# A change to a kernel

A Trainium2 kernel in raw Bass. Each change is traced through the code before it is run; then its result is given, and at the end why.

## The inputs

From the reference program:

~~~python
kernel_name = 'mk_conv_seq_d4_conv_nchw512_r4_7381de'
~~~

The reference program's inputs, by name, type and shape:

~~~text
x: float32 [16, 128, 16, 16]
L0_conv_w1: float32 [16, 256]
L0_conv_b1: float32 [16]
L0_conv_w2: float32 [128, 16]
L0_conv_b2: float32 [128]
L1_conv_reduce_w: float32 [64, 128]
L1_conv_reduce_b: float32 [64]
L1_conv_dw_w: float32 [64, 1, 3, 3]
L1_conv_dw_b: float32 [64]
L1_conv_bn_gamma: float32 [64]
L1_conv_bn_beta: float32 [64]
L1_conv_bn_mean: float32 [64]
L1_conv_bn_var: float32 [64]
L1_conv_gate_w1: float32 [8, 64]
L1_conv_gate_b1: float32 [8]
L1_conv_gate_w2: float32 [64, 8]
L1_conv_gate_b2: float32 [64]
L1_conv_temperature: float32 [8, 1, 1]
L1_conv_post_w: float32 [128, 128]
L1_conv_post_b: float32 [128]
L2_conv_gamma: float32 [128]
L2_conv_beta: float32 [128]
L2_conv_w_qkv: float32 [384, 128]
L2_conv_b_qkv: float32 [384]
L2_conv_w_proj: float32 [128, 128]
L2_conv_b_proj: float32 [128]
L3_conv_Wq: float32 [128, 128, 3, 3]
L3_conv_Wk: float32 [128, 128, 3, 3]
L3_conv_Wv: float32 [128, 128, 3, 3]
L3_conv_Wc: float32 [128, 128, 3, 3]
L3_conv_gamma: float32 [128]
L3_conv_beta: float32 [128]
~~~

## The kernel

This version passes the check below. Parts that the changes do not touch are left out, as marked.

~~~python
from contextlib import ExitStack
import numpy as np
import concourse.bass as bass
from concourse import mybir
N, C, H, W = 16, 128, 16, 16
HW = H * W
PAIRS = N // 2
PX = 2 * HW
P = 128
CH = HW // P
HID0 = 2 * C // 16
MID = C // 2
HID1 = MID // 8
HEADS = 8
DH = C // HEADS
SLOT = 32
QUADS = HEADS * SLOT // P
TAPS = 9
PW = W + 2
GC = C // 32
GPX = P // N
BATCH = 4
BATCHES = HW // GPX // BATCH
L2_SCALE = DH ** -0.5
L3_SCALE = float(1.0 / np.sqrt(np.float32(C)))
FAR = -1e30
STAGE = {1: 0, 3: 1, 4: 2, 5: 3, 6: 4, 7: 5, 9: 6, 10: 7, 11: 8, 13: 9, 14: 10, 15: 11, 16: 12, 17: 13, 18: 14,
         20: 15, 21: 16}
STAGES = 17
SLOTS = 3 * HEADS
TAPS_IN = [0, 0, 0, 1, 2, 2, 2, 2, 3, 1, 1, 1, 1, 1, 1, 0, 3, 1, 1, 1, 1, 1, 1, 0]
CONV_OUT = {7: 0, 14: 1, 22: 2}
LAG = 2
OUT_SLOT = 2 * HEADS + LAG
F32 = mybir.dt.float32
F32R = mybir.dt.float32r
ALU = mybir.AluOpType
ACT = mybir.ActivationFunctionType
X = mybir.AxisListType.X
SMALL = [("ident", P), ("lo_rows", 1), ("hi_rows", 1), ("one_row", 1), ("sign_b", 1),
         ("w1x", HID0), ("w1o", HID0), ("w2", C), ("b1", 1), ("b2", 1),
         ("reduce_w", MID), ("reduce_b", 1), ("dw", TAPS), ("dw_b", 1), ("bn_gamma", 1), ("bn_beta", 1),
         ("bn_mean", 1), ("bn_var", 1), ("gb1", 1), ("gb2", 1), ("bq", QUADS), ("bv", 1), ("bproj", 1),
         ("wproj", C),
         ("gw1", 2 * HID1), ("gw2", P), ("fwd", CH * 2 * P), ("mask1", P), ("mask3", P), ("group", P),
         ("mean_all", P), ("inv_aa", HW), ("inv_bb", HW), ("inv_ab", HW), ("even_a", HW), ("even_b", HW),
         ("temp", 1), ("post1", C), ("post2", C), ("post_b", 1), ("combine", 2 * SLOT),
         ("gn_gamma", 1), ("gn_beta", 1), ("wq", QUADS * P), ("wk", QUADS * P),
         ("bk", QUADS), ("wv", C), ("ln_gamma", 1), ("ln_beta", 1)]
AT, _o = {}, 0
for _n, _w in SMALL:
    AT[_n] = (_o, _o + _w)
    _o += _w
SMALL_W = _o
FIRST_W = AT["gw1"][0]
def program(nc, x, small, convs, out):
    with ExitStack() as ctx:
        def sb(name, shape, dt=F32):
            return ctx.enter_context(nc.sbuf_tensor(name, shape, dt))
        def sem(name):
            return ctx.enter_context(nc.semaphore(name))
        cst = sb("cst", [P, SMALL_W])
        def c(name, rows=P, r0=0):
            a, b = AT[name]
            return cst[r0:r0 + rows, a:b]
        w_stage = sb("w_stage", [P, TAPS * C])
        w_hi = sb("w_hi", [P, 3, TAPS, C], F32R)
        w_lo = sb("w_lo", [P, 3, TAPS, C], F32R)
        neg_b2 = sb("neg_b2", [P, 1])
        neg_gb2 = sb("neg_gb2", [P, 1])
        bn_scale = sb("bn_scale", [P, 1])
        bn_shift = sb("bn_shift", [P, 1])
        bn_tmp = sb("bn_tmp", [P, 2])
        bq_lo = sb("bq_lo", [P, QUADS])
        proj_bias = sb("proj_bias", [P, 1])
# ... lines 76 to 165 left out
        w3 = qk[:, :, :, :].rearrange("p s q x -> p (s q x)")
        w3_hi, w3_lo = w3[:, 0:TAPS * C], w3[:, TAPS * C:2 * TAPS * C]
        virt = qkv3[0]
        act3 = qkv3[1]
# ... lines 170 to 179 left out
        bank = [ctx.enter_context(nc.psum_tensor(f"bank{n}", [P, 512], F32)) for n in range(8)]
        FRONT = (0, 1)
        S_BANK = 2
        ST_BANK = (3, 4)
        O_BANK = (5, 6)
        H_BANK = (S_BANK, FRONT[1])
        CONV = 7
        def s_bank(n):
            if n < HEADS:
                return O_BANK[n % 2]
            return O_BANK[1] if n < HEADS + HEADS // 2 + LAG and n % 2 else S_BANK
        def s_before(n):
            return max([k + 1 for k in range(n) if s_bank(k) == s_bank(n)], default=0)
# ... lines 193 to 199 left out
        o0_done, o0_scaled, diff0_done, sum_x_done = sem("o0_done"), sem("o0_scaled"), sem("diff0_done"), sem("sum_x_done")
        hid0_done, hid0_relu, z0_done, z0_exp = sem("hid0_done"), sem("hid0_relu"), sem("z0_done"), sem("z0_exp")
        z0_chain, x1_done = sem("z0_chain"), sem("x1_done")
        red_done, red_copied, dw_tap, xr_done, n2_done = sem("red_done"), sem("red_copied"), sem("dw_tap"), sem("xr_done"), sem("n2_done")
        n2m_done, rn_done, xh_done = sem("n2m_done"), sem("rn_done"), sem("xh_done")
        hid1_done, hid1_relu, z1_done, z1_exp, z1_chain = sem("hid1_done"), sem("hid1_relu"), sem("z1_done"), sem("z1_exp"), sem("z1_chain")
        xht_done, xht_copied, dft_done, ab_copied = sem("xht_done"), sem("xht_copied"), sem("dft_done"), sem("ab_copied")
        b_signed_done, squares_done = sem("b_signed_done"), sem("squares_done")
        dot1_done, even_done, filt_done = sem("dot1_done"), sem("even_done"), sem("filt_done")
        logit1_done, nmax1_done, att1_exp, att1_chain = sem("logit1_done"), sem("nmax1_done"), sem("att1_exp"), sem("att1_chain")
        even_copied, filt_scaled, patt_done, patt_copied = sem("even_copied"), sem("filt_scaled"), sem("patt_done"), sem("patt_copied")
        y1_done, x2_done = sem("y1_done"), sem("x2_done")
        gn_chain, gsum_done, gvar_done, grstd_done, xn_done = sem("gn_chain"), sem("gsum_done"), sem("gvar_done"), sem("grstd_done"), sem("xn_done")
        qk_done, v_done, qk_high, qk_low, v_copied = sem("qk_done"), sem("v_done"), sem("qk_high"), sem("qk_low"), sem("v_copied")
        k_rows, v_high, p_split = sem("k_rows"), sem("v_high"), sem("p_split")
        s_done, s_max, maxt_done, maxt_copied = sem("s_done"), sem("s_max"), sem("maxt_done"), sem("maxt_copied")
        st_done, st_exp, pv_done, den_done, h_scaled = sem("st_done"), sem("st_exp"), sem("pv_done"), sem("den_done"), sem("h_scaled")
        o2_copied, ot_done, x2_res_done = sem("o2_copied"), sem("ot_done"), sem("x2_res_done")
        ht_done, ht_copied, proj_done, x3_done = sem("ht_done"), sem("ht_copied"), sem("proj_done"), sem("x3_done")
        x3_kept = sem("x3_kept")
        pad_hi_done, pad_lo_done, conv_done, conv_copied = sem("pad_hi_done"), sem("pad_lo_done"), sem("conv_done"), sem("conv_copied")
        dot3_done, v3t_done, logit3_done, nmax3_done = sem("dot3_done"), sem("v3t_done"), sem("logit3_done"), sem("nmax3_done")
        att3_exp, att3_inv_done, att3_scaled, att3t_done = sem("att3_exp"), sem("att3_inv_done"), sem("att3_scaled"), sem("att3t_done")
        att3t_copied, v3t_copied, virt_done, virt_copied = sem("att3t_copied"), sem("v3t_copied"), sem("virt_done"), sem("virt_copied")
        ln_chain, tot3_done, var3_done, rstd3_done, ln_ready = sem("ln_chain"), sem("tot3_done"), sem("var3_done"), sem("rstd3_done"), sem("ln_ready")
        act3_done, last_hi, last_lo, last_conv = sem("act3_done"), sem("last_hi"), sem("last_lo"), sem("last_conv")
        y_done, y_stored = sem("y_done"), sem("y_stored")
        def tiled(t):
            return t[:, :].rearrange("p (t n x) -> p n t x", n=N, x=GPX)
        def halves(t):
            return t[:, :, :].rearrange("p m (e k) -> p m e k", e=2)
        def after(eng, s, value):
            if not (isinstance(value, int) and value <= 0):
                eng.wait_ge(s, value)
        x_d = x.rearrange("n c h w -> c n (h w)")
        out_d = out.rearrange("n c h w -> c n (h w)")
        block = ctx.enter_context(nc.Block())
        @block.sync
        def _(sp):
            sp.dma_start(x_in[:, :, :], x_d[:, 0:2, :]).then_inc(x_loaded, 16)
            sp.dma_start(cst[:, 0:FIRST_W], small[:, 0:FIRST_W]).then_inc(cst_loaded, 16)
            sp.dma_start(cst[:, FIRST_W:], small[:, FIRST_W:]).then_inc(cst2_loaded, 16)
            for k in range(4):
                if k:
                    sp.wait_ge(w_split, k)
                sp.dma_start(w_stage[:, :], convs[:, k * TAPS * C:(k + 1) * TAPS * C]).then_inc(wst_loaded, 16)
            with sp.Fori(1, PAIRS) as i:
                sp.wait_ge(xt_done, i)
                sp.wait_ge(o0_done, i)
                sp.wait_ge(sum_x_done, i)
                sp.wait_ge(diff0_done, i)
                sp.dma_start(x_in[:, :, :], x_d[:, bass.ds(2 * i, 2), :]).then_inc(x_loaded, 16)
            with sp.Fori(0, PAIRS) as i:
                sp.wait_ge(y_done, i + 1)
                sp.dma_start(out_d[:, bass.ds(2 * i, 2), :], y[:, bass.ds(i * PX, PX)]
                             .rearrange("p (m x) -> p m x", m=2)).then_inc(y_stored, 16)
            sp.wait_ge(y_stored, 16 * PAIRS)
        @block.gpsimd
        def _(pool):
            pool.memset(pow_half[:, :], -0.5).then_inc(pool_set, 1)
            pool.memset(red[:, :, :], 0.0).then_inc(pool_set, 1)
            pool.memset(pads[:, :, :, :, :].bitcast(F32), 0.0).then_inc(pool_set, 1)
            pool.memset(nmax2[:, :, :, :, :], 0.0).then_inc(pool_set, 1)
            pool.memset(v_t[:, :, :, :, :].bitcast(F32), 0.0).then_inc(pool_set, 1)
            pool.wait_ge(vec_pre, 1)
            pool.wait_ge(pool_set, 1)
            pool.tensor_tensor(bn_tmp[:, 1:2], bn_tmp[:, 0:1], pow_half[:, 0:1], ALU.pow).then_inc(bn_pow, 1)
            def split_weights(k, hi, lo):
                pool.wait_ge(wst_loaded, 16 * (k + 1))
                pool.tensor_copy(hi, w_stage[:, :]).then_inc(w_split_hi, 1)
                pool.wait_ge(w_split_hi, k + 1)
                pool.tensor_tensor(lo, w_stage[:, :], hi.bitcast(F32), ALU.subtract).then_inc(w_split, 1)
            def parts(k):
                return [t[:, k, :, :].rearrange("p t c -> p (t c)") for t in (w_hi, w_lo)]
            def stage(k, i):
                if k == 3:
                    pool.wait_ge(o0_scaled, 2 * i + 2)
                    pool.wait_ge(x_loaded, 16 * i + 16)
                    pool.tensor_tensor(diff0[:, :, :], x_in[:, :, :], o0[:, :, :], ALU.subtract).then_inc(diff0_done, 1)
                if k == 8:
                    pool.wait_ge(n2m_done, i + 1)
                    pool.tensor_tensor(rn[:, :], n2m[:, :], pow_half[:, 0:1], ALU.pow).then_inc(rn_done, 1)
                if k == 11:
                    pool.wait_ge(ab_copied, i + 1)
                    pool.tensor_tensor(b_signed[:, :], ab[:, 1, :], c("sign_b").to_broadcast([P, P]),
                                       ALU.mult).then_inc(b_signed_done, 1)
                    pool.tensor_tensor(ab_sq[:, :, :], ab[:, :, :], ab[:, :, :], ALU.mult).then_inc(squares_done, 1)
                    pool.tensor_tensor(a_times_b[:, :], ab[:, 0, :], ab[:, 1, :], ALU.mult).then_inc(squares_done, 1)
                if k == 16:
                    pool.wait_ge(gvar_done, i + 1)
                    pool.tensor_tensor(grstd[:, :], gvar[:, :], pow_half[:, 0:2], ALU.pow).then_inc(grstd_done, 1)
            def residual(i):
                pool.wait_ge(x2_done, 2 * i + 2)
                after(pool, x3_done, 2 * i)
                pool.tensor_tensor(x2_res[:, :, :].rearrange("p m x -> p (m x)"),
                                   x2[:, :, :].rearrange("p m x -> p (m x)"),
                                   proj_bias[:, :].to_broadcast([P, PX]), ALU.add).then_inc(x2_res_done, 1)
            def keep(j):
                pool.wait_ge(pad_hi_done, 2 * j + 2)
                pool.tensor_copy(x3[:, bass.ds(j * PX, PX)],
                                 x3_pair[:, :, :].rearrange("p m x -> p (m x)")).then_inc(x3_kept, 1)
            def prob_low(j, n):
                pool.wait_ge(st_exp, 2 * HEADS * j + n + 1)
                if n >= 3:
                    pool.wait_ge(pv_done, 2 * HEADS * j + n - 2)
                pool.tensor_tensor(p_lo[:, n % 3, :, :], prob[:, n % 2, :, :], p_hi[:, n % 3, :, :].bitcast(F32),
                                   ALU.subtract).then_inc(p_split, 1)
            def slots(j, i=None, cj=None):
                before = not (isinstance(j, int) and j == 0)
                residual(j)
                for s in range(SLOTS):
                    if s == 3 and before:
                        keep(j - 1)
                    if s in (0, 4) and cj is None:
                        split_weights(1 + s // 4, *parts(1 + s // 4))
                    if s >= HEADS:
                        prob_low(j, s - HEADS)
                    if s in STAGE and i is not None:
                        stage(STAGE[s], i)
            pool.wait_ge(pool_set, 5)
# ... lines 320 to 326 left out
            slots(0, 1)
            with pool.Fori(2, PAIRS) as i:
                slots(i - 1, i, i - 2)
            slots(PAIRS - 1, None, PAIRS - 2)
            keep(PAIRS - 1)
            pool.wait_ge(pv_done, 2 * HEADS * PAIRS)
            pool.memset(v_flat.bitcast(F32), 0.0).then_inc(pool_set, 1)
            split_weights(3, w3_hi, w3_lo)
# ... lines 335 to 337 left out
        def _(act):
            def conv_copy(i, w):
                act.wait_ge(conv_done, 3 * i + w + 1)
                act.activation(tiled(qkv3[w])[:, bass.ds(2 * i, 2), :, :],
                               bank[CONV][:, :].rearrange("p (m t x) -> p m t x", m=2, x=GPX),
                               ACT.Copy).then_inc(conv_copied, 1)
            def stage(k, i):
                if k == 1:
                    act.wait_ge(e_min_done, i + 1)
                    for m in range(2):
                        act.activation(att0[:, m, :], bank[1][:, m * C:(m + 1) * C], ACT.Exp, bias=e_min[:, m:m + 1],
                                       scale=-1.0, accum_out=att0_sum[:, m:m + 1]).then_inc(att0_exp, 1)
                if k == 2:
                    act.wait_ge(att0t_done, i + 1)
                    act.activation(att0_t[:, :, :], bank[0][:, 0:2 * C], ACT.Copy).then_inc(att0t_copied, 1)
                if k == 3:
                    act.wait_ge(o0_done, i + 1)
                    act.wait_ge(att0_inv_done, i + 1)
                    after(act, x1_done, 2 * i)
                    for m in range(2):
                        act.activation(o0[:, m, :], bank[1][:, m * HW:(m + 1) * HW], ACT.Identity,
                                       scale=att0_inv[:, m:m + 1], accum_out=sum_o0[:, m:m + 1]).then_inc(o0_scaled, 1)
                if k == 4:
                    act.wait_ge(hid0_done, i + 1)
                    act.activation(hid0[:, :], bank[0][0:HID0, 0:2], ACT.Relu, bias=c("b1", HID0),
                                   scale=1.0 / HW).then_inc(hid0_relu, 1)
                if k == 5:
                    act.wait_ge(z0_done, i + 1)
                    act.activation(z0[:, :], bank[1][:, 0:2], ACT.Exp, bias=neg_b2[:, :], scale=-1.0).then_inc(z0_exp, 1)
                if k == 6:
                    act.wait_ge(red_done, i + 1)
                    act.activation(red[:, 1:H + 1, 1:W + 1], bank[0][:, 0:HW].rearrange("p (h w) -> p h w", w=W),
                                   ACT.Identity, bias=c("reduce_b")).then_inc(red_copied, 1)
                if k == 8:
                    act.wait_ge(dw_tap, TAPS * i + TAPS)
                    act.activation(xr[:, :], even[:, :], ACT.Relu, bias=bn_shift[:, :],
                                   scale=bn_scale[:, :], accum_out=sum_xr[:, :]).then_inc(xr_done, 1)
                    act.wait_ge(xr_done, i + 1)
                    act.activation(sq_junk[:, :], xr[:, :], ACT.Square, accum_out=n2[:, :]).then_inc(n2_done, 1)
                if k == 9:
                    act.wait_ge(hid1_done, i + 1)
                    act.activation(hid1[:, :], bank[1][0:2 * HID1, 0:1], ACT.Relu, bias=c("gb1", 2 * HID1),
                                   scale=1.0 / HW).then_inc(hid1_relu, 1)
                if k == 10:
                    act.wait_ge(z1_done, i + 1)
                    act.activation(z1[:, :], bank[0][:, 0:1], ACT.Exp, bias=neg_gb2[:, :], scale=-1.0).then_inc(z1_exp, 1)
                if k == 11:
                    act.wait_ge(dft_done, i + 1)
                    act.activation(ab[:, :, :], bank[0][:, 0:2 * P], ACT.Copy).then_inc(ab_copied, 1)
                if k == 12:
                    act.wait_ge(even_done, i + 1)
                    act.activation(even[:, :], bank[0][:, 0:HW], ACT.Copy).then_inc(even_copied, 1)
                    act.wait_ge(nmax1_done, i + 1)
                    act.activation(att1[:, :], logit1[:, :], ACT.Exp, bias=nmax1[:, :],
                                   accum_out=att1_sum[:, :]).then_inc(att1_exp, 1)
                if k == 13:
                    act.wait_ge(filt_done, i + 1)
                    act.wait_ge(z1_chain, 3 * i + 3)
                    act.activation(filt[:, :], bank[1][:, 0:HW], ACT.Identity, scale=fscale[:, :]).then_inc(filt_scaled, 1)
            def o2_copy(j, m, half):
                act.wait_ge(pv_done, 2 * HEADS * j + HEADS * m + HEADS // 2 * (half + 1))
                after(act, ot_done, 2 * j + m)
                act.activation(o2[:, QUADS * half:QUADS * (half + 1), :].rearrange("p q x -> p (q x)"),
                               bank[O_BANK[half]][:, :], ACT.Copy).then_inc(o2_copied, 1)
            def h_copy(j, m):
                act.wait_ge(ht_done, 2 * j + m + 1)
                act.activation(h_c[:, m, :], bank[H_BANK[m]][:, 0:HW], ACT.Copy).then_inc(ht_copied, 1)
            def qk_high_parts(i, what):
                for q in range(QUADS):
                    if what == "q":
                        act.wait_ge(qk_done, 4 * i + q + 1)
                        act.activation(q_hm[:, q, :], bank[FRONT[q]][:, :], ACT.Identity, bias=bq_lo[:, q:q + 1],
                                       scale=c("lo_rows")).then_inc(qk_high, 1)
                    else:
                        act.wait_ge(qk_done, 4 * i + QUADS + q + 1)
                        act.activation(k_hi[:, q, :], bank[ST_BANK[q]][:, :], ACT.Identity,
                                       bias=c("bk")[:, q:q + 1]).then_inc(qk_high, 1)
            def slots(j, i=None, cj=None):
                for s in range(SLOTS):
                    n = s - HEADS
                    if s == 1 and not (isinstance(j, int) and j == 0):
                        h_copy(j - 1, 1)
                    if n >= 0:
                        scores = bank[ST_BANK[n % 2]][:, :]
                        act.wait_ge(st_done, 2 * HEADS * j + n + 1)
                        if n >= 3:
                            act.wait_ge(pv_done, 2 * HEADS * j + n - 2)
                        act.activation(p_hi[:, n % 3, :, :], scores, ACT.Exp, scale=L2_SCALE)
                        if n >= 2:
                            act.wait_ge(p_split, 2 * HEADS * j + n - 1)
                        act.activation(prob[:, n % 2, :, :], scores, ACT.Exp, scale=L2_SCALE).then_inc(st_exp, 1)
                    if n == HEADS // 2 + LAG - 1 or n == HEADS + HEADS // 2 + LAG - 1:
                        o2_copy(j, n // HEADS, 0)
                    if n == HEADS + LAG - 1:
                        o2_copy(j, 0, 1)
                    if s == OUT_SLOT + 1:
                        h_copy(j, 0)
                    if s in CONV_OUT and cj is not None:
                        conv_copy(cj, CONV_OUT[s])
                    if s in STAGE and i is not None:
                        stage(STAGE[s], i)
                if i is not None:
                    qk_high_parts(i, "q")
                o2_copy(j, 1, 1)
                if i is not None:
                    qk_high_parts(i, "k")
            act.wait_ge(vec_set, 5)
            act.wait_ge(cst_loaded, 16)
            act.wait_ge(pool_set, 7)
            for k in range(STAGES):
                stage(k, 0)
            qk_high_parts(0, "q")
            qk_high_parts(0, "k")
            slots(0, 1)
            with act.Fori(2, PAIRS) as i:
                slots(i - 1, i, i - 2)
            slots(PAIRS - 1, None, PAIRS - 2)
            h_copy(PAIRS - 1, 1)
            for w in range(3):
                conv_copy(PAIRS - 1, w)
            for b in range(BATCHES + 1):
                if b < BATCHES:
                    act.wait_ge(nmax3_done, b + 1)
                    if b >= 2:
                        act.wait_ge(att3_scaled, b - 1)
                    for g in range(BATCH):
                        act.activation(att3[b % 2][:, g * P:(g + 1) * P], logit3[b % 2][:, g * P:(g + 1) * P], ACT.Exp,
                                       bias=nmax3[:, b % 2, g:g + 1],
                                       accum_out=att3_sum[:, b % 2, g:g + 1]).then_inc(att3_exp, 1)
                    act.wait_ge(v3t_done, b + 1)
                    if b >= 2:
                        act.wait_ge(virt_done, b - 1)
                    act.activation(v3_t[:, b % 2, :, :], bank[2 + b % 2][:, :], ACT.Copy).then_inc(v3t_copied, 1)
                if b >= 1:
                    act.wait_ge(att3t_done, b)
                    act.activation(att3_t[(b - 1) % 2], bank[4 + (b - 1) % 2][:, :], ACT.Copy).then_inc(att3t_copied, 1)
            act.wait_ge(ln_ready, 1)
            with act.Fori(0, N) as n:
                act.activation(act3[:, bass.ds(n * HW, HW)].rearrange("p (t x) -> p t x", x=GPX),
                               tiled(virt)[:, bass.ds(n, 1), :, :], ACT.Relu, bias=lb[:, bass.ds(n, 1)],
                               scale=la[:, bass.ds(n, 1)]).then_inc(act3_done, 1)
        @block.vector
        def _(dve):
            dve.memset(ones_r[:, :].bitcast(F32), 1.0).then_inc(vec_set, 1)
            dve.wait_ge(cst_loaded, 16)
            dve.tensor_scalar(bn_tmp[:, 0:1], c("bn_var"), 1e-5, None, ALU.add).then_inc(vec_pre, 1)
            dve.tensor_scalar(neg_b2[:, :], c("b2"), -1.0, None, ALU.mult).then_inc(vec_set, 1)
            dve.tensor_scalar(neg_gb2[:, :], c("gb2"), -1.0, None, ALU.mult).then_inc(vec_set, 1)
            dve.tensor_scalar(bq_lo[:, :], c("bq"), c("lo_rows"), None, ALU.mult).then_inc(vec_set, 1)
            dve.tensor_tensor(bn_shift[:, :], c("dw_b"), c("bn_mean"), ALU.subtract).then_inc(vec_pre, 1)
            dve.wait_ge(bn_pow, 1)
            dve.tensor_tensor(bn_scale[:, :], bn_tmp[:, 1:2], c("bn_gamma"), ALU.mult).then_inc(vec_pre, 1)
            dve.wait_ge(vec_pre, 3)
            dve.scalar_tensor_tensor(bn_shift[:, :], bn_shift[:, :], bn_scale[:, :], c("bn_beta"),
                                     ALU.mult, ALU.add).then_inc(vec_set, 1)
            dve.wait_ge(bias_mm, 1)
            dve.tensor_tensor(proj_bias[:, :], bank[CONV][:, 0:1], c("bproj"), ALU.add).then_inc(vec_set, 1)
            dve.wait_ge(vec_set, 6)
            dve.wait_ge(pool_set, 7)
            def stage(k, i):
                if k == 0:
# ... lines 499 to 519 left out
                if k in (6, 7, 8):
                    dve.wait_ge(red_copied, i + 1)
                    for t in range(3 * (k - 6), 3 * (k - 5)):
                        tap = red[:, t // 3:t // 3 + H, t % 3:t % 3 + W]
                        wt = c("dw")[:, t:t + 1]
                        if t == 0:
                            dve.tensor_scalar(dwa, tap, wt, None, ALU.mult).then_inc(dw_tap, 1)
                        else:
                            dve.wait_ge(dw_tap, TAPS * i + t)
                            dve.scalar_tensor_tensor(dwa, tap, wt, dwa, ALU.mult,
                                                     ALU.add).then_inc(dw_tap, 1)
# ... lines 531 to 547 left out
                if k == 12:
                    if isinstance(i, int) and i == 0:
                        dve.wait_ge(cst2_loaded, 16)
                    dve.wait_ge(dot1_done, i + 1)
# ... lines 552 to 598 left out
            def qk_low_parts(i, what):
                for q in range(QUADS):
                    if what == "q":
                        dve.wait_ge(qk_high, 4 * i + q + 1)
                        dve.scalar_tensor_tensor(q_hl[:, q, :], bank[FRONT[q]][:, :], c("bq")[:, q:q + 1],
                                                 q_hm[:, q, :].bitcast(F32), ALU.add, ALU.subtract).then_inc(qk_low, 1)
                    else:
                        dve.wait_ge(qk_high, 4 * i + QUADS + q + 1)
                        dve.scalar_tensor_tensor(k_lo[:, q, :], bank[ST_BANK[q]][:, :], c("bk")[:, q:q + 1],
                                                 k_hi[:, q, :].bitcast(F32), ALU.add, ALU.subtract).then_inc(qk_low, 1)
            def values(i):
                dve.wait_ge(v_done, i + 1)
                for m in range(2):
                    v = bank[S_BANK][:, m * HW:(m + 1) * HW].rearrange("p (n a d) -> p n a d", a=2, d=DH)
                    v_m = v_t[:, m, :, :, :].rearrange("p k t (a e z) -> p (k t) a e z", a=3, e=2)
                    v_h, v_l = [v_m[:, :, 0:3:2, e, 0:DH] for e in range(2)]
                    dve.tensor_copy(v_h, v).then_inc(v_high, 1)
                    dve.wait_ge(v_high, 2 * i + m + 1)
                    dve.tensor_tensor(v_l, v, v_h.bitcast(F32), ALU.subtract).then_inc(v_copied, 1)
                for q in range(QUADS):
                    dve.wait_ge(qk_low, 4 * i + QUADS + q + 1)
                    dve.tensor_scalar(k_lo[:, q, :], k_lo[:, q, :].bitcast(F32), c("hi_rows"), c("one_row"),
                                      ALU.mult, ALU.add).then_inc(k_rows, 1)
            def join_max(j, m):
                dve.wait_ge(maxt_done, 2 * j + m + 1)
                if m:
                    dve.wait_ge(st_done, 2 * HEADS * j + HEADS)
                dve.scalar_tensor_tensor(q_max[:, :, :], q_hl[:, :, m * HW:(m + 1) * HW].bitcast(F32), c("hi_rows"),
                                         bank[ST_BANK[1]][:, :].rearrange("p (q x) -> p q x", q=QUADS),
                                         ALU.mult, ALU.add).then_inc(maxt_copied, 1)
            def row_max(j, n):
                m, h = n // HEADS, n % HEADS
                dve.wait_ge(s_done, 2 * HEADS * j + n + 1)
                col = SLOT * (h % 4) + DH
                dve.tensor_reduce(nmax2[:, m, :, h // 4, col:col + 1],
                                  bank[s_bank(n)][:, :].rearrange("p (k s) -> p k s", k=CH), X, ALU.max,
                                  negate=True).then_inc(s_max, 1)
            def normalise(j, m):
                out_h = bank[S_BANK][:, :].rearrange("p (n w) -> p n w", w=SLOT)
                dve.wait_ge(ot_done, 2 * j + m + 1)
                dve.reciprocal(den2[:, :, :].rearrange("p k h -> p (k h)"), out_h[:, :, DH]).then_inc(den_done, 1)
                dve.wait_ge(den_done, 2 * j + m + 1)
                dve.tensor_tensor(h_t[:, :, :].rearrange("p k (h d) -> p (k h) d", d=DH), out_h[:, :, 0:DH],
                                  den2[:, :, :].rearrange("p k h -> p (k h)").unsqueeze(2)
                                  .to_broadcast([P, CH * HEADS, DH]), ALU.mult).then_inc(h_scaled, 1)
            def add_x2(j, m):
                dve.wait_ge(proj_done, 2 * j + m + 1)
                dve.wait_ge(x2_res_done, j + 1)
                after(dve, x3_kept, j)
                dve.tensor_tensor(x3_pair[:, m, :], bank[H_BANK[m]][:, HW:2 * HW], x2_res[:, m, :],
                                  ALU.add).then_inc(x3_done, 1)
            def pad(j, m):
                after(dve, conv_done, 3 * j)
                dve.wait_ge(x3_done, 2 * j + m + 1)
                x3_m = x3_pair[:, m, :].rearrange("p (h w) -> p h w", w=W)
                hi, lo = [t[0][:, m, 1:H + 1, 1:W + 1] for t in (pad_hi, pad_lo)]
                dve.tensor_copy(hi, x3_m).then_inc(pad_hi_done, 1)
                dve.wait_ge(pad_hi_done, 2 * j + m + 1)
                dve.tensor_tensor(lo, x3_m, hi.bitcast(F32), ALU.subtract).then_inc(pad_lo_done, 1)
            def slots(j, i=None):
                for s in range(SLOTS):
                    if s in (HEADS, 2 * HEADS):
                        join_max(j, s // HEADS - 1)
                    if s == 2 and not (isinstance(j, int) and j == 0):
                        add_x2(j - 1, 1)
                        pad(j - 1, 1)
                    if s < 2 * HEADS:
                        row_max(j, s)
                    if s == 3:
                        qk_low_parts(j, "k")
                    if s == 5:
                        values(j)
                    if s == OUT_SLOT:
                        normalise(j, 0)
                    if s == OUT_SLOT + 2:
                        add_x2(j, 0)
                    if s in STAGE and i is not None:
                        stage(STAGE[s], i)
                if i is not None:
                    qk_low_parts(i, "q")
                pad(j, 0)
                normalise(j, 1)
            for k in range(STAGES):
                stage(k, 0)
            qk_low_parts(0, "q")
            slots(0, 1)
            with dve.Fori(2, PAIRS) as i:
                slots(i - 1, i)
            slots(PAIRS - 1)
            add_x2(PAIRS - 1, 1)
            pad(PAIRS - 1, 1)
            mask = c("mask3").unsqueeze(1).to_broadcast([P, BATCH, P])
            for b in range(BATCHES + 2):
                if b < BATCHES:
                    dve.wait_ge(dot3_done, b + 1)
                    if b >= 2:
                        dve.wait_ge(att3_exp, BATCH * (b - 1))
                    logits = logit3[b % 2].rearrange("p (g x) -> p g x", g=BATCH)
                    dve.scalar_tensor_tensor(logits, bank[b % 2][:, :].rearrange("p (g x) -> p g x", g=BATCH),
                                             L3_SCALE, mask, ALU.mult, ALU.add).then_inc(logit3_done, 1)
                    dve.wait_ge(logit3_done, b + 1)
                    dve.tensor_reduce(nmax3[:, b % 2, :], logits, X, ALU.max, negate=True).then_inc(nmax3_done, 1)
                a = b - 1
                if 0 <= a < BATCHES:
                    dve.wait_ge(att3_exp, BATCH * (a + 1))
                    after(dve, att3_scaled, a)
                    dve.reciprocal(att3_inv[:, :], att3_sum[:, a % 2, :]).then_inc(att3_inv_done, 1)
                    dve.wait_ge(att3_inv_done, a + 1)
                    if a >= 2:
                        dve.wait_ge(att3t_done, a - 1)
                    dve.tensor_tensor(att3_n[a % 2].rearrange("p (g x) -> p g x", g=BATCH),
                                      att3[a % 2].rearrange("p (g x) -> p g x", g=BATCH),
                                      att3_inv[:, :].unsqueeze(2).to_broadcast([P, BATCH, P]),
                                      ALU.mult).then_inc(att3_scaled, 1)
                a = b - 2
                if a >= 0:
                    dve.wait_ge(virt_done, a + 1)
                    dve.tensor_copy(virt[:, a * BATCH * P:(a + 1) * BATCH * P], bank[6 + a % 2][:, :]).then_inc(virt_copied, 1)
            dve.wait_ge(virt_copied, BATCHES)
            for n in range(N):
                dve.bn_stats(stats3[:, n, :], tiled(virt)[:, n, :, :]).then_inc(ln_chain, 1)
            k = N
            dve.wait_ge(ln_chain, k)
            dve.tensor_tensor(msq3[:, :, :], halves(stats3)[:, :, :, 1], halves(stats3)[:, :, :, 1],
                              ALU.mult).then_inc(ln_chain, 1)
            dve.wait_ge(ln_chain, k + 1)
            dve.scalar_tensor_tensor(halves(stats3)[:, :, :, 2], halves(stats3)[:, :, :, 2], 2.0 / HW,
                                     msq3[:, :, :], ALU.mult, ALU.add).then_inc(ln_chain, 1)
            dve.wait_ge(tot3_done, 1)
            dve.tensor_copy(tmv3[:, :, :].rearrange("p n k -> p (n k)"), bank[0][:, 0:2 * N]).then_inc(ln_chain, 1)
            dve.wait_ge(ln_chain, k + 3)
            dve.tensor_tensor(tm3[:, :], tmv3[:, :, 0], tmv3[:, :, 0], ALU.mult).then_inc(ln_chain, 1)
            dve.wait_ge(ln_chain, k + 4)
# ... lines 732 to 740 left out
            def split_act(i, s):
                dve.wait_ge(act3_done, 4 * i + 2 * s + 2)
                after(dve, last_conv, 2 * i + s - 1)
                r = act3[:, bass.ds((2 * i + s) * PX, PX)].rearrange("p (m h w) -> p m h w", m=2, w=W)
                for m in range(2):
                    dve.tensor_copy(pad_hi[s][:, m, 1:H + 1, 1:W + 1], r[:, m, :, :]).then_inc(last_hi, 1)
                dve.wait_ge(last_hi, 4 * i + 2 * s + 2)
                for m in range(2):
                    ins = dve.tensor_tensor(pad_lo[s][:, m, 1:H + 1, 1:W + 1], r[:, m, :, :],
                                            pad_hi[s][:, m, 1:H + 1, 1:W + 1].bitcast(F32), ALU.subtract)
                ins.then_inc(last_lo, 1)
            def add_residual(i, s):
                dve.wait_ge(last_conv, 2 * i + s + 1)
                dve.tensor_tensor(y[:, bass.ds((2 * i + s) * PX, PX)], bank[s][:, :],
                                  x3[:, bass.ds((2 * i + s) * PX, PX)], ALU.add).then_inc(y_done, 1)
            def last_round(i):
                split_act(i, 0)
                if not (isinstance(i, int) and i == 0):
                    add_residual(i - 1, 1)
                split_act(i, 1)
                add_residual(i, 0)
            dve.wait_ge(x3_kept, PAIRS)
            dve.wait_ge(conv_done, 3 * PAIRS)
            dve.wait_ge(pool_set, 8)
            last_round(0)
            with dve.Fori(1, PAIRS // 2) as i:
                last_round(i)
            add_residual(PAIRS // 2 - 1, 1)
        @block.tensor
        def _(pe):
            mm, tr = pe.matmul, pe.transpose
            ident = c("ident")
            def conv_taps(w, slot, dst, t0, t1, s=None):
                if w < 3:
                    hi, lo = w_hi[:, w, :, :], w_lo[:, w, :, :]
                else:
                    hi, lo = [a.rearrange("p (t c) -> p t c", t=TAPS) for a in (w3_hi, w3_lo)]
                last = None
                for t in range(t0, t1):
                    r = [p[slot][:, :, t // 3:t // 3 + H, t % 3:t % 3 + W] for p in (pad_hi, pad_lo)]
                    mm(dst, hi[:, t, :], r[0], start=(t == 0), stop=False)
                    mm(dst, hi[:, t, :], r[1], start=False, stop=False)
                    last = mm(dst, lo[:, t, :], r[0], start=False, stop=(t == TAPS - 1))
                if s is not None and t1 == TAPS:
                    last.then_inc(s, 1)
            def stage(k, i):
# ... lines 787 to 826 left out
                if k == 9:
                    if isinstance(i, int) and i == 0:
                        pe.wait_ge(cst2_loaded, 16)
                    pe.wait_ge(xr_done, i + 1)
# ... lines 831 to 876 left out
            def project(i, what):
                xn_all = xn[:, :, :].rearrange("p m x -> p (m x)")
                if what == "q":
                    pe.wait_ge(xn_done, 5 * i + 5)
                if what == "k":
                    after(pe, st_exp, 2 * HEADS * i)
                if what in "qk":
                    for q in range(QUADS):
                        dst = bank[(FRONT if what == "q" else ST_BANK)[q]][:, :]
                        mm(dst, c("w" + what)[:, q * P:(q + 1) * P], xn_all, start=True, stop=True).then_inc(qk_done, 1)
                if what == "v":
                    after(pe, h_scaled, 2 * i)
                    for m in range(2):
                        for k in range(CH):
                            o = (m * CH + k) * C
                            ins = mm(bank[S_BANK][:, o:o + C], xn[:, m, k * P:(k + 1) * P], c("wv"), start=True, stop=True)
                    ins.then_inc(v_done, 1)
            def scores(j, n):
# ... lines 895 to 901 left out
                elif s_bank(n) == S_BANK:
                    pe.wait_ge(v_copied, 2 * j + 2)
                else:
                    after(pe, o2_copied, 4 * j)
                for k in range(CH):
# ... lines 907 to 925 left out
            def maxima_t(j, m):
                pe.wait_ge(s_max, 2 * HEADS * j + HEADS * (m + 1))
                if m:
                    pe.wait_ge(st_exp, 2 * HEADS * j + HEADS)
                else:
                    pe.wait_ge(qk_low, 4 * j + 2 * QUADS)
                for q in range(QUADS):
                    for k in range(CH):
                        o = q * HW + k * P
                        ins = tr(bank[ST_BANK[1]][:, o:o + P], nmax2[:, m, k, q, :], ident)
                ins.then_inc(maxt_done, 1)
            def values(j, n):
                m, h = n // HEADS, n % HEADS
                pe.wait_ge(p_split, 2 * HEADS * j + n + 1)
                if n == 0:
                    pe.wait_ge(v_copied, 2 * j + 2)
                if h % 4 == 0:
                    after(pe, o2_copied, 4 * j + 2 * m + h // 4 - 1)
                if n == HEADS // 2:
                    pe.wait_ge(s_max, 2 * HEADS * j + HEADS + HEADS // 2 + LAG)
                t, a = h // 2, h % 2
                dst = bank[O_BANK[t // 2]][:, t % 2 * HW:(t % 2 + 1) * HW]
                for k in range(CH):
                    v = v_t[:, m, k, t, a * 2 * SLOT:a * 2 * SLOT + P]
                    mm(dst, v, p_hi[:, n % 3, k, :], start=(a == 0 and k == 0), stop=False)
                    ins = mm(dst, v, p_lo[:, n % 3, k, :], start=False, stop=(a == 1 and k == CH - 1))
                ins.then_inc(pv_done, 1)
            def result_t(j, m):
                pe.wait_ge(o2_copied, 4 * j + 2 * m + 2)
                if m:
                    pe.wait_ge(x3_done, 2 * j + 1)
                else:
                    pe.wait_ge(s_max, 2 * HEADS * (j + 1))
                for k in range(CH):
                    for t in range(2 * QUADS):
                        o = k * HW + t * 2 * SLOT
                        ins = mm(bank[S_BANK][:, o:o + 2 * SLOT], o2[:, t, k * P:(k + 1) * P], c("combine"),
                                 start=True, stop=True)
                ins.then_inc(ot_done, 1)
            def heads_t(j, m):
                pe.wait_ge(h_scaled, 2 * j + m + 1)
                for k in range(CH):
                    ins = tr(bank[H_BANK[m]][:, k * P:(k + 1) * P], h_t[:, k, :], ident)
                ins.then_inc(ht_done, 1)
            def project_out(j, m):
                pe.wait_ge(ht_copied, 2 * j + m + 1)
                mm(bank[H_BANK[m]][:, HW:2 * HW], c("wproj"), h_c[:, m, :], start=True, stop=True).then_inc(proj_done, 1)
            def convolve(j, t0, t1):
                for t in range(t0, t1):
                    if t == 0:
                        pe.wait_ge(pad_lo_done, 2 * j + 2)
                    elif t % TAPS == 0:
                        pe.wait_ge(conv_copied, 3 * j + t // TAPS)
                    conv_taps(t // TAPS, 0, bank[CONV][:, :], t % TAPS, t % TAPS + 1, conv_done)
            def slots(j, i=None, cj=None):
                before = not (isinstance(j, int) and j == 0)
                for s in range(SLOTS):
                    n = s - HEADS
                    if n in (0, HEADS):
                        maxima_t(j, n // HEADS)
                    if n >= 0 and n % HEADS:
                        scores_t(j, n)
                    if n < HEADS:
                        scores(j, s)
                    if s == 1:
                        project(j, "v")
                    if s == 1 and before:
                        heads_t(j - 1, 1)
                    if s == 2 and before:
                        project_out(j - 1, 1)
                    if cj is not None:
                        convolve(cj, sum(TAPS_IN[:s]), sum(TAPS_IN[:s + 1]))
                    if n >= LAG:
                        values(j, n - LAG)
                    if s == OUT_SLOT:
                        result_t(j, 0)
                    if s == OUT_SLOT + 1:
                        heads_t(j, 0)
                    if s == OUT_SLOT + 2:
                        project_out(j, 0)
                    if s in STAGE and i is not None:
                        stage(STAGE[s], i)
                    if n in (0, HEADS):
                        scores_t(j, n)
                values(j, 2 * HEADS - 2)
                if i is not None:
                    project(i, "q")
                values(j, 2 * HEADS - 1)
                if i is not None:
                    project(i, "k")
                result_t(j, 1)
                if cj is not None:
                    pe.wait_ge(conv_copied, 3 * cj + 3)
            pe.wait_ge(cst_loaded, 16)
            mm(bank[CONV][:, 0:1], c("wproj"), c("bv"), start=True, stop=True).then_inc(bias_mm, 1)
            pe.wait_ge(vec_set, 6)
            for k in range(STAGES):
                stage(k, 0)
            for what in "qk":
                project(0, what)
            slots(0, 1)
            pe.wait_ge(w_split, 3)
            with pe.Fori(2, PAIRS) as i:
                slots(i - 1, i, i - 2)
            slots(PAIRS - 1, None, PAIRS - 2)
            heads_t(PAIRS - 1, 1)
            project_out(PAIRS - 1, 1)
            convolve(PAIRS - 1, 0, 3 * TAPS)
            pe.wait_ge(conv_copied, 3 * PAIRS)
            pe.wait_ge(x3_done, 2 * PAIRS)
            q3, k3, v3 = qkv3
            def dots(b):
                if b >= 2:
                    pe.wait_ge(logit3_done, b - 1)
                for g in range(BATCH):
                    px = slice((b * BATCH + g) * P, (b * BATCH + g + 1) * P)
                    ins = mm(bank[b % 2][:, g * P:(g + 1) * P], q3[:, px], k3[:, px], start=True, stop=True)
                ins.then_inc(dot3_done, 1)
                if b >= 2:
                    pe.wait_ge(v3t_copied, b - 1)
                for g in range(BATCH):
                    px = slice((b * BATCH + g) * P, (b * BATCH + g + 1) * P)
                    ins = tr(bank[2 + b % 2][:, g * C:(g + 1) * C], v3[:, px], ident)
                ins.then_inc(v3t_done, 1)
            for b in range(BATCHES + 2):
                if b < BATCHES:
                    dots(b)
                a = b - 2
                if a >= 0:
                    pe.wait_ge(att3t_copied, a + 1)
                    pe.wait_ge(v3t_copied, a + 1)
                    if a >= 2:
                        pe.wait_ge(virt_copied, a - 1)
                    for g in range(BATCH):
                        ins = mm(bank[6 + a % 2][:, g * P:(g + 1) * P], v3_t[:, a % 2, g, :],
                                 att3_t[a % 2][:, g * P:(g + 1) * P], start=True, stop=True)
                    ins.then_inc(virt_done, 1)
                a = b - 1
                if 0 <= a < BATCHES:
                    pe.wait_ge(att3_scaled, a + 1)
                    if a >= 2:
                        pe.wait_ge(att3t_copied, a - 1)
                    for g in range(BATCH):
                        ins = tr(bank[4 + a % 2][:, g * P:(g + 1) * P], att3_n[a % 2][:, g * P:(g + 1) * P], ident)
                    ins.then_inc(att3t_done, 1)
            pe.wait_ge(ln_chain, N + 2)
            mm(bank[0][:, 0:2 * N], c("mean_all"), halves(stats3)[:, :, 0, 1:3], start=True, stop=False)
            mm(bank[0][:, 0:2 * N], c("mean_all"), halves(stats3)[:, :, 1, 1:3], start=False, stop=True).then_inc(tot3_done, 1)
            pe.wait_ge(ln_ready, 1)
            pe.wait_ge(w_split, 4)
            def last_convs(i):
                for s in range(2):
                    pe.wait_ge(last_lo, 2 * i + s + 1)
                    after(pe, y_done, 2 * i + s - 1)
                    conv_taps(3, s, bank[s][:, :], 0, TAPS, last_conv)
            last_convs(0)
            with pe.Fori(1, PAIRS // 2) as i:
                last_convs(i)
def constants():
# ... lines 1085 to 1092 left out
    for u in range(H):
        for v in range(W):
            if (u, v) not in seen:
                pairs.append((u, v))
                seen |= {(u, v), (-u % H, -v % W)}
    h, w = np.divmod(np.arange(HW), W)
    angle = lambda f: 2 * np.pi * ((f[0] * h + f[1] * w) % H) / H
    root = float(np.sqrt(HW))
    a = [np.cos(angle(f)) / root for f in half[:2]] + [np.sqrt(2) * np.cos(angle(f)) / root for f in pairs]
# ... lines 1102 to 1116 left out
_OUT = ((N, C, H, W), "float32")
def kernel(**inputs):
    import numpy as _np
    import concourse.bacc as _bacc
    from concourse import mybir as _mybir
    from concourse.bass_utils import run_bass_kernel_spmd as _run
    a = {k: _np.asarray(v) for k, v in inputs.items()}
    col = lambda v: v.reshape(-1, 1)
    twice = lambda v: _np.concatenate([v, v], 0)
    q_rows = _np.array([[3 * DH * (4 * q + s // SLOT) + s % DH for s in range(P)] for q in range(QUADS)])
    v_rows = _np.array([3 * DH * h + 2 * DH + d for h in range(HEADS) for d in range(DH)])
# ... lines 1128 to 1137 left out
    t["reduce_b"] = twice(col(a["L1_conv_reduce_b"]))
    t["dw"] = twice(a["L1_conv_dw_w"].reshape(MID, TAPS))
    for k in ("dw_b", "bn_gamma", "bn_beta", "bn_mean", "bn_var"):
        t[k] = twice(col(a["L1_conv_" + k]))
# ... lines 1142 to 1155 left out
    for k, (b, e) in AT.items():
        small[:t[k].shape[0], b:e] = t[k]
    convs = _np.concatenate([a["L3_conv_W" + k].transpose(1, 2, 3, 0).reshape(C, TAPS * C) for k in "qkvc"], 1)
    arrays = {"x": _np.ascontiguousarray(a["x"]), "small": small, "convs": _np.ascontiguousarray(convs)}
    nc = _bacc.Bacc("TRN2", target_bir_lowering=False, num_devices=1)
    ap = {k: nc.dram_tensor(k, v.shape, _mybir.dt.from_np(v.dtype), kind="ExternalInput").ap()
          for k, v in arrays.items()}
    out = nc.dram_tensor("out", _OUT[0], _mybir.dt.from_np(_np.dtype(_OUT[1])), kind="ExternalOutput").ap()
# ... lines 1164 to 1167 left out
~~~

## The check

Each version is built for the chip and then run in the instruction-level simulator with its race detector on. The run must end, and the outputs must be finite and agree with the reference within bounds. A version can fail by a data race, a semaphore race, a deadlock, NaN or inf, wrong values, a read of memory that it has not written, or a refusal by the build. The simulator fills memory that was never written with NaN and refuses most reads of bytes that still belong to an earlier tile.

## Change 1, to the kernel above

~~~diff
--- before.py
+++ after.py
@@ -30,6 +30,7 @@
 SLOTS = 3 * HEADS
 TAPS_IN = [0, 0, 0, 1, 2, 2, 2, 2, 3, 1, 1, 1, 1, 1, 1, 0, 3, 1, 1, 1, 1, 1, 1, 0]
 CONV_OUT = {7: 0, 14: 1, 22: 2}
+TAPS_END = (2, 1, 3, 2)
 LAG = 2
 OUT_SLOT = 2 * HEADS + LAG
 F32 = mybir.dt.float32
@@ -239,16 +240,23 @@
             sp.dma_start(x_in[:, :, :], x_d[:, 0:2, :]).then_inc(x_loaded, 16)
             sp.dma_start(cst[:, 0:FIRST_W], small[:, 0:FIRST_W]).then_inc(cst_loaded, 16)
             sp.dma_start(cst[:, FIRST_W:], small[:, FIRST_W:]).then_inc(cst2_loaded, 16)
-            for k in range(4):
+            def load_weights(k):
                 if k:
                     sp.wait_ge(w_split, k)
                 sp.dma_start(w_stage[:, :], convs[:, k * TAPS * C:(k + 1) * TAPS * C]).then_inc(wst_loaded, 16)
-            with sp.Fori(1, PAIRS) as i:
+            def load_x(i):
                 sp.wait_ge(xt_done, i)
                 sp.wait_ge(o0_done, i)
                 sp.wait_ge(sum_x_done, i)
                 sp.wait_ge(diff0_done, i)
                 sp.dma_start(x_in[:, :, :], x_d[:, bass.ds(2 * i, 2), :]).then_inc(x_loaded, 16)
+            load_weights(0)
+            load_weights(1)
+            load_x(1)
+            load_weights(2)
+            load_weights(3)
+            with sp.Fori(2, PAIRS) as i:
+                load_x(i)
             with sp.Fori(0, PAIRS) as i:
                 sp.wait_ge(y_done, i + 1)
                 sp.dma_start(out_d[:, bass.ds(2 * i, 2), :], y[:, bass.ds(i * PX, PX)]
@@ -432,7 +440,7 @@
                         o2_copy(j, 0, 1)
                     if s == OUT_SLOT + 1:
                         h_copy(j, 0)
-                    if s in CONV_OUT and cj is not None:
+                    if s in CONV_OUT and cj is not None and not (i is None and CONV_OUT[s] == 2):
                         conv_copy(cj, CONV_OUT[s])
                     if s in STAGE and i is not None:
                         stage(STAGE[s], i)
@@ -453,6 +461,7 @@
                 slots(i - 1, i, i - 2)
             slots(PAIRS - 1, None, PAIRS - 2)
             h_copy(PAIRS - 1, 1)
+            conv_copy(PAIRS - 2, 2)
             for w in range(3):
                 conv_copy(PAIRS - 1, w)
             for b in range(BATCHES + 1):
@@ -676,7 +685,7 @@
                         stage(STAGE[s], i)
                 if i is not None:
                     qk_low_parts(i, "q")
-                pad(j, 0)
+                    pad(j, 0)
                 normalise(j, 1)
             for k in range(STAGES):
                 stage(k, 0)
@@ -686,6 +695,7 @@
                 slots(i - 1, i)
             slots(PAIRS - 1)
             add_x2(PAIRS - 1, 1)
+            pad(PAIRS - 1, 0)
             pad(PAIRS - 1, 1)
             mask = c("mask3").unsqueeze(1).to_broadcast([P, BATCH, P])
             for b in range(BATCHES + 2):
@@ -979,6 +989,7 @@
                     conv_taps(t // TAPS, 0, bank[CONV][:, :], t % TAPS, t % TAPS + 1, conv_done)
             def slots(j, i=None, cj=None):
                 before = not (isinstance(j, int) and j == 0)
+                taps = 3 * TAPS - (sum(TAPS_END) if i is None else 0)
                 for s in range(SLOTS):
                     n = s - HEADS
                     if n in (0, HEADS):
@@ -994,7 +1005,7 @@
                     if s == 2 and before:
                         project_out(j - 1, 1)
                     if cj is not None:
-                        convolve(cj, sum(TAPS_IN[:s]), sum(TAPS_IN[:s + 1]))
+                        convolve(cj, min(sum(TAPS_IN[:s]), taps), min(sum(TAPS_IN[:s + 1]), taps))
                     if n >= LAG:
                         values(j, n - LAG)
                     if s == OUT_SLOT:
@@ -1010,11 +1021,17 @@
                 values(j, 2 * HEADS - 2)
                 if i is not None:
                     project(i, "q")
-                values(j, 2 * HEADS - 1)
-                if i is not None:
+                    values(j, 2 * HEADS - 1)
                     project(i, "k")
-                result_t(j, 1)
-                if cj is not None:
+                    result_t(j, 1)
+                    if cj is not None:
+                        pe.wait_ge(conv_copied, 3 * cj + 3)
+                else:
+                    for k, step in enumerate((lambda: values(j, 2 * HEADS - 1), lambda: result_t(j, 1),
+                                              lambda: heads_t(j, 1), lambda: project_out(j, 1))):
+                        convolve(cj, taps, taps + TAPS_END[k])
+                        taps += TAPS_END[k]
+                        step()
                     pe.wait_ge(conv_copied, 3 * cj + 3)
             pe.wait_ge(cst_loaded, 16)
             mm(bank[CONV][:, 0:1], c("wproj"), c("bv"), start=True, stop=True).then_inc(bias_mm, 1)
@@ -1028,8 +1045,6 @@
             with pe.Fori(2, PAIRS) as i:
                 slots(i - 1, i, i - 2)
             slots(PAIRS - 1, None, PAIRS - 2)
-            heads_t(PAIRS - 1, 1)
-            project_out(PAIRS - 1, 1)
             convolve(PAIRS - 1, 0, 3 * TAPS)
             pe.wait_ge(conv_copied, 3 * PAIRS)
             pe.wait_ge(x3_done, 2 * PAIRS)
~~~

### Trace

1. The hunks in order.
 - `TAPS_END = (2, 1, 3, 2)`: a new constant, with sum 8.
 - SP: the four weight loads and the first x load are regrouped as W0, W1, x(1), W2, W3, then a loop x(2..7). Touches `w_stage`, `x_in`, `wst_loaded`, `x_loaded`.
 - ACT `slots`: `conv_copy(cj, 2)` is skipped at slot 22 when `i is None`.
 - ACT tail: `conv_copy(PAIRS - 2, 2)` is added after `h_copy(PAIRS - 1, 1)`. Touches bank 7, `qkv3[2]`, `conv_copied`.
 - DVE: `pad(j, 0)` goes under `if i is not None`, and `pad(PAIRS - 1, 0)` is added after `add_x2(PAIRS - 1, 1)`. Touches `pad_hi`/`pad_lo` slot 0 and their semaphores.
 - PE `slots`: a tap limit `taps`, a clamp by `min`, and a new ending for the last pair that interleaves conv taps with `values`, `result_t`, `heads_t`, `project_out`. Touches banks 1, 2, 6, 7.
 - PE tail: the separate `heads_t` and `project_out` calls are removed.

2. SP order, weight side. Can W1, x(1), W2, W3 block one another? W1 waits `w_split >= 1`, supplied by the pool's split of W0; that split needs only `wst_loaded` 16 (its call lies in left-out lines). x(1) waits `xt_done`, `o0_done`, `sum_x_done`, `diff0_done` at 1, all from the prologue `stage(k, 0)`, which depends on x(0). W2 waits `w_split` 2, made by `split_weights(1, ...)` in pool slot 0 of `slots(0, 1)` once `wst_loaded` is 32. W3 waits 3, made in pool slot 4 after `wst_loaded` 48. The only printed PE wait on 3 is `pe.wait_ge(w_split, 3)`, after `slots(0, 1)`. Could that slot set need x(1) before pool slot 0 or 4? Pool's first x(1) user is `stage(3, 1)` in slot 5, and x(1) is now issued before W2 anyway. The chain is acyclic. Each `w_stage` overwrite still follows its split.

3. SP order, x side. Formerly x(1) followed `w_split` 3, which on the pool followed `residual(0)` and so `x2_done` 2. That implied wait is lost. Is there a reader of `x_in` it alone protected? The printed reader is `diff0`, covered by `diff0_done`; the other readers lie in left-out `stage` lines. From i = 2 on, the same four waits are the entire guard of `x_in` for the same `stage` function, and those trips are unchanged. So no printed line gives pair 0 a reader the four miss. `x_loaded` reaches 32 only after consumers of 16 have signalled, and x(2) waits for counts of 2 that need x(1). The counts from loop start 2 remain 16(i+1).

4. Tap counts. The sums of `TAPS_IN` are 9 through slot 7, 12 through 8, 18 through 14, 21 through 16, 27 through 22. When `i` is set, `taps` is 27 and `min` changes nothing. In the last call `taps = 19`: slot 16 emits tap 18 only, and slots 17 to 23 emit (19, 19), empty. The ending emits 19–20, 21, 22–24, 25–26. All 27 appear once. Tap 18 waits `conv_copied` 20, provided by ACT's `conv_copy(6, 1)` in slot 14; tap 17 was emitted in PE slot 14. Tap 26 is `t1 == TAPS` in `conv_taps` and raises `conv_done` to 21. The bank 7 group starts at tap 18 (`start` at t % 9 == 0) and stops at tap 26; no other matmul touches bank 7 between, so its `first_mm` is not disturbed under the zero-region rule of the Trainium skill's PSUM page.

5. Does the new PE ending deadlock? Count with j = 7, cj = 6.
 - `values(7, 15)` waits `p_split` 128: pool slot 23, fed by ACT's `st_exp` 128. That ACT path no longer stops at slot 22 for `conv_done` 21, which it could not have at that point.
 - ACT `o2_copy(7, 1, 1)` waits `pv_done` 128 and makes `o2_copied` 32.
 - `result_t(7, 1)` waits 32 and `x3_done` 15; `add_x2(7, 0)` in DVE slot 20 gives 15. `ot_done` becomes 16.
 - DVE `normalise(7, 1)` now directly follows slot 23, with no `pad(7, 0)` before it. Had the pad stayed, its `after(dve, conv_done, 3 * j)` = 21 would have blocked on tap 26. It gives `h_scaled` 16.
 - `heads_t(7, 1)` waits 16 and gives `ht_done` 16. ACT `h_copy(7, 1)` gives `ht_copied` 16.
 - PE taps 25–26 give `conv_done` 21; `project_out` waits `ht_copied` 16 and gives `proj_done` 16.
 - ACT `conv_copy(6, 2)` follows `h_copy` and waits 21, giving `conv_copied` 21 for the PE's wait.
 The chain ends.

6. DVE tail. `add_x2(7, 1)` waits `proj_done` 16, `x2_res_done` 8, `x3_kept` 7. Is 7 reachable without `pad(7, 0)`? `keep(6)` runs in pool slot 3 of the last set, on `pad_hi_done` 14, from `pad(6, 1)` in DVE slot 2; `pad(6, 0)` ran in `slots(6, 7)`, where `i` is set. Yes. Then `pad(7, 0)` waits `conv_done` 21 and `x3_done` 15, raises `pad_hi_done` to 15 and waits 15; `pad(7, 1)` raises it to 16. The order m = 0 then 1 agrees with the counts. `pad_lo_done` 16 releases `convolve(7, 0, 27)`, and `pad_hi_done` 16 releases `keep(7)`. Overwriting the pads is safe because `conv_done` 21 comes with the last tap that reads them.

7. Does early `heads_t(7, 1)` collide in bank 1? It formerly sat behind `conv_copied` 21. Bank 1's last readers are `h_copy(6, 1)` (ACT, waited through `ht_copied` 14 by `project_out(6, 1)`) and `add_x2(6, 1)` (DVE). The latter raised `x3_done` to 14, and `result_t(7, 1)` waits 15. No front stage runs with `i` None. Then `h_copy(7, 1)` reads bank 1 while PE writes bank 7 only, and `project_out` waits for it. The DVE read waits `proj_done`; the next PE write to bank 1 (`dots`) is behind `x3_done` 16. By the bank × quadrant rule of the Trainium skill's PSUM page, nothing overlaps.

8. Bank 7 hand-over. ACT reads convolution 2 of pair 6 after `conv_done` 21; PE's next write there is `convolve(7, 0, ...)` behind `conv_copied` 21. Later waits are 22 and 23, and ACT increments in order (6,2), (7,0), (7,1), (7,2), reaching 24, the PE's later wait. `conv_copy(6, 2)` fills its own pair's columns of `qkv3[2]`, read by `v3` only after 24. Is a late write harmful to a buffer sharing those bytes? The pair 7 copies land there later still.

9. Pool's tail reuses `qk` for W3 and memsets `v_flat` after `keep(7)` and `pv_done` 128. Neither the moved taps (which use `w_hi`, `w_lo`, `pads` slot 0) nor `heads_t` reads those names. Which pad slot `v_flat` backs is left out; DVE waits `pool_set` 8 before using slot 1. No new operand form appears; `load_x(1)` is the old access with an integer offset, as `conv_copy(PAIRS - 1, w)` already uses.

10. Weighing: the riskiest new access is `heads_t(7, 1)` writing bank 1 without the old `conv_copied` wait, closed by `x3_done` 15 in `result_t` and `ht_copied` 14. The riskiest ordering is `pad(7, 0)`, closed by tap 26 preceding `project_out`. The residual doubt is an unseen reader of `x_in` in the prologue. The forecast is that the version passes.

Verdict before the run: it passes the check (chance of passing: 89 in 100).

### Result

The version passed the check.

## Why change 1 passed

A near version deadlocked:

~~~text
DeadlockException: Deadlock detected!
simulate(): machine quiescent with 42 timeline(s) still parked — deadlock:
  core 0 I-1658: parked on SemWait { wait: SyncWait { sync_type: semaphore, id: 194, ant_name: Some("conv_done"), wait_mode: sem_ge_imm, wait_value: Some(21), wait_reg: None }, receive_overhead_ns: 11 }
  core 0 I-3166: parked on SemWait { wait: SyncWait { sync_type: semaphore, id: 183, ant_name: Some("h_scaled"), wait_mode: sem_ge_imm, wait_value: Some(16), wait_reg: None }, receive_overhead_ns: 29 }
[cut]
~~~

From that version to this one:

~~~diff
--- before.py
+++ after.py
@@ -686,5 +686,5 @@
                 if i is not None:
                     qk_low_parts(i, "q")
-                pad(j, 0)
+                    pad(j, 0)
                 normalise(j, 1)
             for k in range(STAGES):
@@ -696,4 +696,5 @@
             slots(PAIRS - 1)
             add_x2(PAIRS - 1, 1)
+            pad(PAIRS - 1, 0)
             pad(PAIRS - 1, 1)
             mask = c("mask3").unsqueeze(1).to_broadcast([P, BATCH, P])
~~~

The easiest place to break was the DVE end of the last `slots` call. PE now runs `heads_t(7, 1)` before taps 25 and 26, and only tap 26 raises `conv_done` to 21. `heads_t(7, 1)` waits `h_scaled` 16, which DVE's `normalise(7, 1)` supplies. Placing `pad(j, 0)` under `if i is not None:` lets DVE reach that call without waiting on the convolution. `pad(PAIRS - 1, 0)` then runs after `add_x2(PAIRS - 1, 1)`, when `project_out(7, 1)`, behind tap 26, has been issued and finished.

The near version kept `pad(j, 0)` ahead of `normalise(j, 1)` for every pair. Its `after(dve, conv_done, 3 * j)` is 21 at j = 7. In the message I-1658 is parked on `conv_done` 21 and I-3166 on `h_scaled` 16. These are likely DVE's pad and PE's `heads_t`: ACT stands earlier, at `ht_done` 16 in `h_copy`, so its own wait for 21 is not reached. DVE waits for tap 26, PE for the normalise behind that wait. The rule comes from the code: instructions on one engine run in program order, so a wait must not precede the increment that its own producer needs.

The trace in hindsight. Step 5 decided it: it gave the near version's cycle outright, that a kept pad "would have blocked on tap 26", and step 6 checked the moved pad's counts 15 and 16. Recounted: the tap limit is 27 − 8 = 19, tap 18 waits `conv_copied` 20, and `heads_t` follows tap 24. Steps 2, 3 and 9 touch left-out lines: the first weight split, the unseen readers of `x_in`, and the storage behind `v_flat`. The pass settles these doubts for the simulator's check of this version. It shows nothing of a chip run, which is not run.

To carry over. When convolution taps are moved behind a step that waits on another engine, check that engine's program order for a wait on those same taps ahead of the increment the step needs.
